# A change to a kernel

A Trainium2 kernel in Tile for eight cores. Each change is traced through the code before it is run; then its result is given, and at the end why.

## The inputs

From the reference program:

~~~python
kernel_name = 'mk_early_fusion_d1_tok_img1024_r4_64d3b9'
~~~

The reference program's inputs, by name, type and shape, before any split over the cores:

~~~text
x: bfloat16 [8, 512, 256, 4]
txt: bfloat16 [8, 77, 256]
L0_tok_weight: bfloat16 [256, 4]
L0_tok_weighted_sum: bfloat16 [256, 256]
L0_attn_in_proj_weight: bfloat16 [768, 256]
L0_attn_in_proj_bias: bfloat16 [768]
L0_attn_logit_scale: bfloat16 [16, 1, 1]
L0_attn_head_scale: bfloat16 [16, 1, 1]
L0_attn_out_w: bfloat16 [256, 256]
L0_attn_out_b: bfloat16 [256]
L0_ffn_gamma1: bfloat16 [256]
L0_ffn_Wq: bfloat16 [256, 256]
L0_ffn_bq: bfloat16 [256]
L0_ffn_Wdown: bfloat16 [256, 64]
L0_ffn_bdown: bfloat16 [64]
L0_ffn_Wup: bfloat16 [64, 512]
L0_ffn_bup: bfloat16 [512]
L0_ffn_Wo: bfloat16 [256, 256]
L0_ffn_bo: bfloat16 [256]
L0_ffn_gamma2: bfloat16 [256]
L0_ffn_Wg: bfloat16 [256, 8]
L0_ffn_bg: bfloat16 [8]
L0_ffn_We: bfloat16 [8, 256, 256]
~~~

## The kernel

This version passes the check below.

~~~python
import math
import numpy as np
import ml_dtypes
import concourse.bass as bass
import concourse.tile as tile
from concourse import mybir
F32 = mybir.dt.float32
BF16 = mybir.dt.bfloat16
AF = mybir.ActivationFunctionType
OP = mybir.AluOpType
AX = mybir.AxisListType
NEG = -1.0e30
NT = 5
SKEW = 3
GROUPS = [list(range(8))]
def input_shard_spec():
    return {"x": (None, ("core_a", "core_b", "hbm"), None, None)}
def _const_table():
    t = np.zeros((128, 128 + 128 + 64), np.float32)
    t[:, 0:128] = np.eye(128)
    t[:, 128:256] = 1.0
    p = np.arange(128)
    n4 = (p % 32) // 8
    par = (p % 32) // 16
    for c in range(4):
        t[:, 256 + c] = (n4 == c) * 1.0
        t[:, 272 + c] = np.where(n4 == c, 0.0, NEG)
    for c in range(2):
        t[:, 288 + c] = (par == c) * 1.0
        t[:, 304 + c] = np.where(par == c, 0.0, NEG)
    return t.astype(ml_dtypes.bfloat16)
def kernel(tc, ins, outs):
    nc = tc.nc
    out = outs[0]
    x = ins["x"]
    txt = ins["txt"]
    from contextlib import ExitStack
    with ExitStack() as st:
        cp = st.enter_context(tc.tile_pool(name="consts", bufs=1))
        wk = st.enter_context(tc.tile_pool(name="work", bufs=3))
        dp = st.enter_context(tc.tile_pool(name="dram", bufs=5, space=bass.MemoryType.DRAM))
        pt = st.enter_context(tc.tile_pool(name="ptr", bufs=2, space=bass.MemoryType.PSUM))
        pm = st.enter_context(tc.tile_pool(name="pmm", bufs=3, space=bass.MemoryType.PSUM))
        ps = st.enter_context(tc.tile_pool(name="psc", bufs=2, space=bass.MemoryType.PSUM))
        pa = st.enter_context(tc.tile_pool(name="pav", bufs=1, space=bass.MemoryType.PSUM))
        def ct(shape, dt, name):
            return cp.tile(shape, dt, name=name)
        def wt(shape, dt, name, bufs=None):
            return wk.tile(shape, dt, name=name, tag=name)
        def psum_t():
            return pt.tile([128, 1024], BF16, name="trp", tag="trp")
        def psum_m():
            return pm.tile([128, 512], F32, name="mmp", tag="mmp")
        nc.scalar.preload_act_table_set("natural_log_exp_and_others")
        pid = nc.sync.partition_id()
        cst = ct([128, 320], BF16, "cst")
        ctab = nc.inline_tensor(_const_table(), name="ctab")
        nc.sync.dma_start(cst[:], ctab[:])
        ident = cst[:, 0:128]
        ones = cst[:, 128:256]
        ht = [ct([128, 256], BF16, "htxt")]
        nc.gpsimd.memset(ht[0][:], 0.0)
        start = nc.s_assert_within(pid * 10 - (pid // 7) * 3, 0, 67)
        nc.sync.dma_start(ht[0][0:80, :], txt[:, bass.ds(start, 10), :].rearrange("b n f -> n b f"))
        win_raw = ct([128, 6, 256], BF16, "win_raw")
        nc.sync.dma_start(win_raw[:], ins["L0_attn_in_proj_weight"][:, :].rearrange("(c p) f -> p c f", p=128))
        xs = []
        for tt in range(4):
            xt = ct([128, 1024], BF16, f"x{tt}")
            for n in range(16):
                pass
            nc.sync.dma_start(
                xt[:],
                x[:, tt * 16:(tt + 1) * 16, :, :].rearrange("b n i d -> n b (i d)"),
            )
            xs.append(xt)
        ws_raw = ct([128, 2, 256], BF16, "ws_raw")
        nc.sync.dma_start(ws_raw[:], ins["L0_tok_weighted_sum"][:, :].rearrange("(c p) i -> p c i", p=128))
        tw_raw = ct([128, 2, 4], BF16, "tw_raw")
        nc.sync.dma_start(tw_raw[:], ins["L0_tok_weight"][:, :].rearrange("(c p) d -> p c d", p=128))
        wout_raw = ct([128, 2, 256], BF16, "wout_raw")
        nc.sync.dma_start(wout_raw[:], ins["L0_attn_out_w"][:, :].rearrange("(c p) f -> p c f", p=128))
        w2 = ct([128, 2, 768], BF16, "w2")
        nc.sync.dma_start(w2[:, :, 0:256], ins["L0_ffn_Wq"][:, :].rearrange("(c p) f -> p c f", p=128))
        wdown_raw = ct([128, 2, 64], BF16, "wdown_raw")
        nc.sync.dma_start(wdown_raw[:], ins["L0_ffn_Wdown"][:, :].rearrange("(c p) f -> p c f", p=128))
        wup = ct([64, 512], BF16, "wup")
        nc.sync.dma_start(wup[:], ins["L0_ffn_Wup"][:, :])
        wo = ct([128, 2, 256], BF16, "wo")
        nc.sync.dma_start(wo[:], ins["L0_ffn_Wo"][:, :].rearrange("(c p) f -> p c f", p=128))
        wg = ct([128, 2, 8], BF16, "wg")
        nc.sync.dma_start(wg[:], ins["L0_ffn_Wg"][:, :].rearrange("(c p) e -> p c e", p=128))
        we = ct([128, 8, 2, 256], BF16, "we")
        nc.sync.dma_start(we[:], ins["L0_ffn_We"][:, :, :].rearrange("e (c p) f -> p e c f", p=128))
        brow = ct([128, 2056], BF16, "brow")
        nc.gpsimd.memset(brow[:], 0.0)
        def rowload(dst, name, n):
            nc.gpsimd.dma_start(dst, ins[name][:].rearrange("(a f) -> a f", a=1))
        rowload(brow[0:1, 0:768], "L0_attn_in_proj_bias", 768)
        rowload(brow[0:1, 768:1024], "L0_attn_out_b", 256)
        rowload(brow[0:1, 1024:1280], "L0_ffn_bq", 256)
        rowload(brow[0:1, 1792:2048], "L0_ffn_bo", 256)
        rowload(brow[0:1, 2048:2056], "L0_ffn_bg", 8)
        bup = ct([1, 512], BF16, "bup")
        rowload(bup[:], "L0_ffn_bup", 512)
        bdown = ct([64, 1], BF16, "bdown")
        nc.gpsimd.dma_start(bdown[:], ins["L0_ffn_bdown"][:].rearrange("(p a) -> p a", a=1))
        gam_raw = ct([128, 4], BF16, "gam_raw")
        nc.gpsimd.dma_start(gam_raw[:, 0:2], ins["L0_ffn_gamma1"][:].rearrange("(c p) -> p c", p=128))
        nc.gpsimd.dma_start(gam_raw[:, 2:4], ins["L0_ffn_gamma2"][:].rearrange("(c p) -> p c", p=128))
        hs_raw = ct([1, 32], BF16, "hs_raw")
        nc.gpsimd.dma_start(hs_raw[:, 0:16], ins["L0_attn_head_scale"][:, :, :].rearrange("h a b -> (a b) h"))
        nc.gpsimd.dma_start(hs_raw[:, 16:32], ins["L0_attn_logit_scale"][:, :, :].rearrange("h a b -> (a b) h"))
        gam = ct([128, 4], F32, "gam")
        nc.vector.tensor_copy(gam[:], gam_raw[:])
        kc = ct([128, 4], F32, "kc")
        nc.vector.memset(kc[:, 0:1], 1e-5)
        nc.vector.memset(kc[:, 1:2], 1e-11)
        nc.vector.memset(kc[:, 2:3], 1e-6)
        hb = psum_m()
        nc.tensor.matmul(hb[:, 0:32], lhsT=ones[0:1, :], rhs=hs_raw[0:1, :], start=True, stop=True)
        lsadd = ct([128, 32], F32, "lsadd")
        LN17 = 0.5 * 17.0 * math.log(2.0)
        nc.vector.tensor_scalar(lsadd[:, 0:16], hb[:, 16:32], math.log(1.0 / 0.01), LN17, OP.min, OP.add)
        nc.vector.memset(lsadd[:, 16:32], LN17)
        hsb = ct([128, 16], F32, "hsb")
        nc.vector.tensor_copy(hsb[:], hb[:, 0:16])
        winT = ct([128, 2, 768], BF16, "winT")
        for kk in range(2):
            tp = psum_t()
            for r in range(6):
                nc.tensor.transpose(tp[:, r * 128:(r + 1) * 128], win_raw[:, r, kk * 128:(kk + 1) * 128], ident)
            if kk == 0:
                nc.scalar.copy(winT[:, kk, :], tp[:, 0:768])
            else:
                nc.vector.tensor_copy(winT[:, kk, :], tp[:, 0:768])
        tw = ct([128, 2, 4], F32, "tw")
        nc.vector.tensor_copy(tw[:], tw_raw[:])
        diag = ct([128, 2, 4, 128], BF16, "diag")
        for oc in range(2):
            for d in range(4):
                nc.vector.tensor_scalar(diag[:, oc, d, :], ident, tw[:, oc, d:d + 1], None, OP.mult)
        wtok = ct([128, 2, 4, 256], BF16, "wtok")
        for ih in range(2):
            for oc in range(2):
                mp = psum_m()
                nc.tensor.matmul(mp[:], lhsT=ws_raw[:, oc, ih * 128:(ih + 1) * 128],
                                 rhs=diag[:, oc].rearrange("p d o -> p (d o)"), start=True, stop=True)
                dst = wtok[:, ih, :, oc * 128:(oc + 1) * 128]
                src = mp[:].rearrange("p (d o) -> p d o", d=4)
                if oc == 0:
                    nc.scalar.copy(dst, src)
                else:
                    nc.vector.tensor_copy(dst, src)
        woutT = ct([128, 2, 256], BF16, "woutT")
        tp = psum_t()
        for kk in range(2):
            for r in range(2):
                nc.tensor.transpose(tp[:, kk * 256 + r * 128:kk * 256 + (r + 1) * 128],
                                    wout_raw[:, r, kk * 128:(kk + 1) * 128], ident)
        nc.scalar.copy(woutT[:].rearrange("p c f -> p (c f)"), tp[:, 0:512])
        tp = psum_t()
        wdT = ct([64, 256], BF16, "wdT")
        for kk in range(2):
            nc.tensor.transpose(tp[0:64, kk * 128:(kk + 1) * 128], wdown_raw[:, kk, :], ident)
        nc.vector.tensor_copy(wdT[:], tp[0:64, 0:256])
        for kk in range(2):
            mp = psum_m()
            nc.tensor.matmul(mp[:], lhsT=wdT[:, kk * 128:(kk + 1) * 128], rhs=wup[:], start=True, stop=True)
            v4 = mp[:].rearrange("p (h t d) -> p t h d", t=2, d=16)
            nc.scalar.copy(w2[:, kk, 256:768].rearrange("p (t h d) -> p t h d", t=2, d=16), v4)
        mp = psum_m()
        nc.tensor.matmul(mp[0:1, :], lhsT=bdown[:], rhs=wup[:], start=True, stop=False)
        nc.tensor.matmul(mp[0:1, :], lhsT=ones[0:1, 0:1], rhs=bup[:], start=False, stop=True)
        nc.scalar.copy(brow[0:1, 1280:1792].rearrange("p (t h d) -> p t h d", t=2, d=16),
                       mp[0:1, :].rearrange("p (h t d) -> p t h d", t=2, d=16))
        NB = 3
        qkp1, qkp2, vp1, vb2 = [], [], [], []
        for b in range(NB):
            t1 = ct([128, 32, 32], BF16, f"qkp1_{b}")
            nc.gpsimd.tensor_copy(t1[:, 0:16, 16:32], cst[:, 256:272].unsqueeze(1).to_broadcast([128, 16, 16]))
            nc.gpsimd.tensor_copy(t1[:, 16:32, 16:32], cst[:, 272:288].unsqueeze(1).to_broadcast([128, 16, 16]))
            qkp1.append(t1)
            t2 = ct([128, 32, 32], BF16, f"qkp2_{b}")
            nc.gpsimd.tensor_copy(t2[:, 0:16, 16:32], cst[:, 288:304].unsqueeze(1).to_broadcast([128, 16, 16]))
            nc.gpsimd.tensor_copy(t2[:, 16:32, 16:32], cst[:, 304:320].unsqueeze(1).to_broadcast([128, 16, 16]))
            qkp2.append(t2)
            t3 = ct([128, 16, 18], BF16, f"vp1_{b}")
            nc.gpsimd.memset(t3[:], 1.0)
            vp1.append(t3)
            t4 = ct([128, 16, 18], BF16, f"vb2_{b}")
            nc.gpsimd.memset(t4[:], 1.0)
            vb2.append(t4)
        def transpose256(src, dst, scale=None):
            tp = psum_t()
            for kk in range(2):
                nc.tensor.transpose(tp[:, kk * 128:(kk + 1) * 128], src[:, kk * 128:(kk + 1) * 128], ident)
            if scale is None:
                nc.scalar.copy(dst[:].rearrange("p c t -> p (c t)"), tp[:, 0:256])
            else:
                for kk in range(2):
                    nc.scalar.activation(dst[:, kk, :], tp[:, kk * 128:(kk + 1) * 128], AF.Copy,
                                         scale=scale[:, kk:kk + 1])
        def softmax_av(S, Vt, scale, name):
            mx = wt([128, 16], F32, name + "mx")
            S3 = S[:].rearrange("p (a m) -> p a m", a=16)
            nc.vector.reduce_max(mx[:], S3, axis=AX.X)
            sm = wt([128, 16, 32], F32, name + "sm")
            nc.vector.tensor_tensor(sm[:], S3, mx[:].unsqueeze(2).to_broadcast([128, 16, 32]), OP.subtract)
            p = wt([128, 16, 32], BF16, name + "p")
            nc.scalar.activation(p[:], sm[:], AF.Exp, scale=scale)
            pT = wt([128, 16, 32], BF16, name + "pT")
            nc.vector.transpose(pT[:].rearrange("p a m -> p (a m)"), p[:].rearrange("p a m -> p (a m)"))
            av = pa.tile([128, 512], F32, name="avp", tag="avp")
            av3 = av[:, 0:16 * 20].rearrange("p (a d) -> p a d", d=20)
            for a in range(16):
                for j in range(4):
                    sl = slice(32 * j, 32 * j + 32)
                    nc.tensor.matmul(av3[sl, a, 0:17], lhsT=pT[sl, a, :], rhs=Vt[sl, a, 0:17],
                                     start=True, stop=True)
            rec = wt([128, 16], F32, name + "rec")
            nc.vector.reciprocal(rec[:], av3[:, :, 16])
            o = wt([128, 16, 16], BF16, name + "o")
            nc.vector.tensor_tensor(o[:], av3[:, :, 0:16], rec[:].unsqueeze(2).to_broadcast([128, 16, 16]), OP.mult)
            return o
        def proj(lhs, rhs, bias, mp, lo, n):
            o = mp[:, lo:lo + n]
            nc.tensor.matmul(o, lhsT=ones, rhs=bias, start=True, stop=False)
            for kk in range(2):
                nc.tensor.matmul(o, lhsT=lhs[:, kk, :], rhs=rhs(kk), start=False, stop=kk == 1)
        def rstd_act(dst, var, bias, scale):
            nc.scalar.activation(dst, var, AF.Ln, bias=bias, scale=scale)
            nc.scalar.activation(dst, dst, AF.Exp, scale=-0.5)
        def run(t):
            b = t % NB
            if t == 0:
                hsb_t = ht[0]
                h = wt([128, 256], F32, "h")
                nc.vector.tensor_copy(h[:], ht[0][:])
                hin = h
            else:
                xr = xs[t - 1][:].rearrange("p (i d) -> p d i", d=4)
                tp = psum_t()
                xT = wt([128, 8, 128], BF16, "xT")
                for ih in range(2):
                    for d in range(4):
                        c = ih * 4 + d
                        nc.tensor.transpose(tp[:, c * 128:(c + 1) * 128], xr[:, d, ih * 128:(ih + 1) * 128], ident)
                nc.scalar.copy(xT[:, 0:4, :].rearrange("p c t -> p (c t)"), tp[:, 0:512])
                nc.vector.tensor_copy(xT[:, 4:8, :].rearrange("p c t -> p (c t)"), tp[:, 512:1024])
                hp = psum_m()
                for c in range(8):
                    nc.tensor.matmul(hp[:, 0:256], lhsT=xT[:, c, :], rhs=wtok[:, c // 4, c % 4, :],
                                     start=c == 0, stop=c == 7)
                h = wt([128, 256], F32, "h")
                nc.scalar.copy(h[:], hp[:, 0:256])
            yield
            bs = wt([128, 6], F32, "bs1")
            nc.vector.bn_stats(bs[:], h[:])
            mv = wt([128, 2], F32, "mv1")
            nc.vector.bn_aggr(mv[:], bs[:])
            rs = wt([128, 1], F32, "rs1")
            rstd_act(rs[:], mv[:, 1:2], kc[:, 0:1], 1.0)
            xn = wt([128, 256], BF16, "xn1")
            nc.vector.tensor_scalar(xn[:], h[:], mv[:, 0:1], rs[:], OP.subtract, OP.mult)
            xnT = wt([128, 2, 128], BF16, "xnT1")
            transpose256(xn, xnT)
            yield
            qk = psum_m()
            proj(xnT, lambda kk: winT[:, kk, 0:512], brow[:, 0:512], qk, 0, 512)
            vv = psum_m()
            proj(xnT, lambda kk: winT[:, kk, 512:768], brow[:, 512:768], vv, 0, 256)
            nc.vector.tensor_tensor(vp1[b][:, :, 0:16], vv[:, 0:256].rearrange("p (h d) -> p h d", d=16),
                                    hsb[:].unsqueeze(2).to_broadcast([128, 16, 16]), OP.mult)
            yield
            sq = wt([128, 32, 16], F32, "sq")
            nc.scalar.activation(sq[:].rearrange("p h d -> p (h d)"), qk[:], AF.Square)
            ssq = wt([128, 32], F32, "ssq")
            nc.vector.reduce_sum(ssq[:], sq[:], axis=AX.X)
            nc.vector.tensor_scalar(ssq[:], ssq[:], 1e-24, None, OP.max)
            lnq = wt([128, 32], F32, "lnq")
            nc.scalar.activation(lnq[:], ssq[:], AF.Ln, scale=float(2 ** 17))
            nc.vector.scalar_tensor_tensor(lnq[:], lnq[:], -0.5, lsadd[:], OP.mult, OP.add)
            rn = wt([128, 32], F32, "rn")
            nc.scalar.activation(rn[:], lnq[:], AF.Exp)
            nc.vector.tensor_tensor(qkp1[b][:, :, 0:16], qk[:].rearrange("p (h d) -> p h d", d=16),
                                    rn[:].unsqueeze(2).to_broadcast([128, 32, 16]), OP.mult)
            qkT = wt([128, 32, 32], BF16, "qkT1")
            nc.vector.transpose(qkT[:].rearrange("p h t -> p (h t)"), qkp1[b][:].rearrange("p h c -> p (h c)"))
            yield
            S = ps.tile([128, 512], F32, name="sp", tag="sp")
            for hh in range(16):
                for j in range(4):
                    sl = slice(32 * j, 32 * j + 32)
                    nc.tensor.matmul(S[sl, hh * 32:(hh + 1) * 32], lhsT=qkT[sl, hh, :], rhs=qkT[sl, 16 + hh, :],
                                     start=True, stop=True)
            yield
            o1 = softmax_av(S, vp1[b], 1.0, "a1")
            yield
            oT = wt([128, 2, 128], BF16, "oT1")
            transpose256(o1[:].rearrange("p h d -> p (h d)"), oT)
            ap = psum_m()
            proj(oT, lambda kk: woutT[:, kk, :], brow[:, 768:1024], ap, 0, 256)
            h2 = wt([128, 256], F32, "h2")
            nc.vector.tensor_tensor(h2[:], ap[:, 0:256], h[:], OP.add)
            yield
            bs2 = wt([128, 6], F32, "bs2")
            nc.vector.bn_stats(bs2[:], h2[:])
            mv2 = wt([128, 2], F32, "mv2")
            nc.vector.bn_aggr(mv2[:], bs2[:])
            r2 = wt([128, 2], F32, "r2")
            nc.scalar.activation(r2[:, 0:1], mv2[:, 1:2], AF.Ln, bias=kc[:, 0:1])
            nc.scalar.activation(r2[:, 1:2], mv2[:, 1:2], AF.Ln, bias=kc[:, 1:2], scale=1.0 + 1e-6)
            nc.scalar.activation(r2[:], r2[:], AF.Exp, scale=-0.5)
            xf = wt([128, 256], F32, "xf")
            nc.vector.tensor_scalar(xf[:], h2[:], mv2[:, 0:1], r2[:, 0:1], OP.subtract, OP.mult)
            h1 = wt([128, 256], BF16, "h1")
            nc.vector.tensor_scalar(h1[:], h2[:], mv2[:, 0:1], r2[:, 1:2], OP.subtract, OP.mult)
            yield
            h1T = wt([128, 2, 128], BF16, "h1T")
            transpose256(h1, h1T, gam[:, 0:2])
            qk2 = psum_m()
            proj(h1T, lambda kk: w2[:, kk, 0:512], brow[:, 1024:1536], qk2, 0, 512)
            v2 = psum_m()
            proj(h1T, lambda kk: w2[:, kk, 512:768], brow[:, 1536:1792], v2, 0, 256)
            nc.scalar.copy(qkp2[b][:, :, 0:16], qk2[:].rearrange("p (h d) -> p h d", d=16))
            v2s = wt([128, 256], BF16, "v2s")
            nc.scalar.copy(v2s[:], v2[:, 0:256])
            vd = dp.tile([16, 8, 256], BF16, name="vd", tag="vd")
            nc.sync.dma_start(vd[:].rearrange("i q f -> q i f"), v2s[:])
            nc.sync.dma_start(vb2[b][:, :, 0:16], vd[:].rearrange("i q (g d) -> (q g) i d", d=16))
            yield
            qkT2 = wt([128, 2, 16, 2, 16], BF16, "qkT2")
            for s_ in range(2):
                nc.vector.transpose(qkT2[:, s_].rearrange("p i t h -> p h t i"),
                                    qkp2[b][:, s_ * 16:(s_ + 1) * 16, :])
            S2 = ps.tile([128, 512], F32, name="sp", tag="sp")
            for i in range(16):
                for j in range(4):
                    sl = slice(32 * j, 32 * j + 32)
                    nc.tensor.matmul(S2[sl, i * 32:(i + 1) * 32], lhsT=qkT2[sl, 0, i].rearrange("p t h -> p (t h)"),
                                     rhs=qkT2[sl, 1, i].rearrange("p t h -> p (t h)"), start=True, stop=True)
            yield
            o2 = softmax_av(S2, vb2[b], 0.25, "a2")
            yield
            o2r = wt([128, 256], BF16, "o2r")
            od = dp.tile([16, 8, 256], BF16, name="od", tag="od")
            nc.sync.dma_start(od[:].rearrange("i q (g d) -> (q g) i d", d=16), o2[:])
            nc.sync.dma_start(o2r[:], od[:].rearrange("i q f -> q i f"))
            yield
            o2T = wt([128, 2, 128], BF16, "o2T")
            transpose256(o2r, o2T)
            wp = psum_m()
            proj(o2T, lambda kk: wo[:, kk, :], brow[:, 1792:2048], wp, 0, 256)
            x2 = wt([128, 256], F32, "x2")
            nc.vector.tensor_tensor(x2[:], wp[:, 0:256], xf[:], OP.add)
            yield
            sq2 = wt([128, 256], F32, "sq2")
            ss2 = wt([128, 1], F32, "ss2")
            nc.scalar.activation(sq2[:], x2[:], AF.Square, accum_out=ss2[:])
            r3 = wt([128, 1], F32, "r3")
            rstd_act(r3[:], ss2[:], kc[:, 2:3], 1.0 / 256.0)
            h3 = wt([128, 256], BF16, "h3")
            nc.vector.tensor_scalar(h3[:], x2[:], r3[:], None, OP.mult)
            yield
            h3T = wt([128, 2, 128], BF16, "h3T")
            transpose256(h3, h3T, gam[:, 2:4])
            gp = psum_m()
            proj(h3T, lambda kk: wg[:, kk, :], brow[:, 2048:2056], gp, 0, 8)
            gm = wt([128, 1], F32, "gm")
            nc.vector.reduce_max(gm[:], gp[:, 0:8], axis=AX.X, negate=True)
            ge = wt([128, 8], F32, "ge")
            gs = wt([128, 1], F32, "gs")
            nc.scalar.activation(ge[:], gp[:, 0:8], AF.Exp, bias=gm[:], accum_out=gs[:])
            gr = wt([128, 1], F32, "gr")
            nc.vector.reciprocal(gr[:], gs[:])
            gt = wt([128, 8], BF16, "gt")
            nc.vector.tensor_scalar(gt[:], ge[:], gr[:], None, OP.mult)
            yield
            gb = wt([128, 8, 128], BF16, "gb")
            for half in range(2):
                gbp = psum_m()
                for e4 in range(4):
                    e = half * 4 + e4
                    nc.tensor.matmul(gbp[:, e4 * 128:(e4 + 1) * 128], lhsT=gt[:, e:e + 1].to_broadcast([128, 128]),
                                     rhs=ident, start=True, stop=True)
                nc.scalar.copy(gb[:, half * 4:half * 4 + 4, :].rearrange("p e t -> p (e t)"), gbp[:])
            hg = wt([128, 2, 8, 128], BF16, "hg")
            for kk in range(2):
                nc.vector.tensor_tensor(hg[:, kk], gb[:], h3T[:, kk:kk + 1, :].to_broadcast([128, 8, 128]), OP.mult)
            base = wt([128, 256], F32, "base")
            nc.gpsimd.tensor_tensor(base[:], h2[:], x2[:], OP.add)
            yield
            mo = psum_m()
            for e in range(8):
                for kk in range(2):
                    nc.tensor.matmul(mo[:, 0:256], lhsT=hg[:, kk, e, :], rhs=we[:, e, kk, :],
                                     start=e == 0 and kk == 0, stop=e == 7 and kk == 1)
            res = wt([128, 256], BF16, "res")
            nc.vector.tensor_tensor(res[:], mo[:, 0:256], base[:], OP.add)
            yield
            every = ct([128, 8, 256], BF16, f"every{t}")
            with tc.collective(replica_groups=GROUPS, shared_outs=[every[:]], sems=1) as cc:
                (recv,) = cc.sems
                inc = cc.remote_dma_broadcast_einops(every[:], res[:], remote_sem=recv, repeat="R p f -> S p R f")
                cc.wait_inc(recv, inc, acquire=[every[:]])
            for r in range(8):
                if t > 0:
                    n0 = r * 64 + (t - 1) * 16
                    nc.sync.dma_start(out[:, n0:n0 + 16, :].rearrange("b n f -> n b f"), every[:, r, :])
                elif r < 7:
                    n0 = 512 + r * 10
                    nc.sync.dma_start(out[:, n0:n0 + 10, :].rearrange("b n f -> n b f"), every[0:80, r, :])
                else:
                    nc.sync.dma_start(out[:, 582:589, :].rearrange("b n f -> n b f"), every[24:80, r, :])
        gens = [run(t) for t in range(NT)]
        NS = 18
        order = sorted([(s_ + SKEW * t, t, s_) for t in range(NT) for s_ in range(NS)])
        for _, t, s_ in order:
            next(gens[t], None)
~~~

## The check

Each version is built for the chip and then run in the instruction-level simulator with its race detector on. The run must end, and the outputs must be finite and agree with the reference within bounds. A version can fail by a data race, a semaphore race, a deadlock, NaN or inf, wrong values, a read of memory that it has not written, or a refusal by the build. The simulator fills memory that was never written with NaN and refuses most reads of bytes that still belong to an earlier tile. Tile gives a tile its slot at its first write; tiles of one tag take their slots in the order in which the code first writes them, while other ready work may be reordered; a deadlock over slots is found when the kernel is built.

## Change 1, to the kernel above

~~~diff
--- before.py
+++ after.py
@@ -16,7 +16,7 @@
 def input_shard_spec():
     return {"x": (None, ("core_a", "core_b", "hbm"), None, None)}
 def _const_table():
-    t = np.zeros((128, 128 + 128 + 64), np.float32)
+    t = np.zeros((128, 128 + 128 + 64 + 256), np.float32)
     t[:, 0:128] = np.eye(128)
     t[:, 128:256] = 1.0
     p = np.arange(128)
@@ -28,6 +28,9 @@
     for c in range(2):
         t[:, 288 + c] = (par == c) * 1.0
         t[:, 304 + c] = np.where(par == c, 0.0, NEG)
+    for c in range(2):
+        for h in range(16):
+            t[h, 320 + c * 128:320 + (c + 1) * 128] = (h == c * 8 + p // 16) * 1.0
     return t.astype(ml_dtypes.bfloat16)
 def kernel(tc, ins, outs):
     nc = tc.nc
@@ -38,6 +41,7 @@
     with ExitStack() as st:
         cp = st.enter_context(tc.tile_pool(name="consts", bufs=1))
         wk = st.enter_context(tc.tile_pool(name="work", bufs=3))
+        ev = st.enter_context(tc.tile_pool(name="evd", bufs=1, space=bass.MemoryType.DRAM))
         dp = st.enter_context(tc.tile_pool(name="dram", bufs=5, space=bass.MemoryType.DRAM))
         pt = st.enter_context(tc.tile_pool(name="ptr", bufs=2, space=bass.MemoryType.PSUM))
         pm = st.enter_context(tc.tile_pool(name="pmm", bufs=3, space=bass.MemoryType.PSUM))
@@ -53,7 +57,7 @@
             return pm.tile([128, 512], F32, name="mmp", tag="mmp")
         nc.scalar.preload_act_table_set("natural_log_exp_and_others")
         pid = nc.sync.partition_id()
-        cst = ct([128, 320], BF16, "cst")
+        cst = ct([128, 576], BF16, "cst")
         ctab = nc.inline_tensor(_const_table(), name="ctab")
         nc.sync.dma_start(cst[:], ctab[:])
         ident = cst[:, 0:128]
@@ -62,69 +66,81 @@
         nc.gpsimd.memset(ht[0][:], 0.0)
         start = nc.s_assert_within(pid * 10 - (pid // 7) * 3, 0, 67)
         nc.sync.dma_start(ht[0][0:80, :], txt[:, bass.ds(start, 10), :].rearrange("b n f -> n b f"))
+        def rows128(name):
+            return ins[name][:, :].rearrange("(c p) f -> p c f", p=128)
+        def rowload(eng, dst, src):
+            eng.dma_start(dst, src.rearrange("(a f) -> a f", a=1))
+        def colload(eng, dst, src):
+            eng.dma_start(dst, src.rearrange("(c p) -> p c", p=128))
         win_raw = ct([128, 6, 256], BF16, "win_raw")
-        nc.sync.dma_start(win_raw[:], ins["L0_attn_in_proj_weight"][:, :].rearrange("(c p) f -> p c f", p=128))
+        ws_raw = ct([128, 2, 256], BF16, "ws_raw")
+        tw_raw = ct([128, 2, 4], BF16, "tw_raw")
+        wout_raw = ct([128, 2, 256], BF16, "wout_raw")
+        w2 = ct([128, 2, 768], BF16, "w2")
+        wdown_raw = ct([128, 2, 64], BF16, "wdown_raw")
+        wup_raw = ct([65, 512], BF16, "wup_raw")
+        wo = ct([128, 2, 256], BF16, "wo")
+        wg = ct([128, 2, 8], BF16, "wg")
+        we = ct([128, 8, 2, 256], BF16, "we")
+        brow = ct([128, 1288], BF16, "brow")
+        obrow = ct([128, 512], BF16, "obrow")
+        bvc = ct([128, 2], BF16, "bvc")
+        bdown = ct([65, 1], BF16, "bdown")
+        gam_raw = ct([128, 4], BF16, "gam_raw")
+        ls_raw = ct([1, 16], BF16, "ls_raw")
+        hs_col = ct([16, 1], BF16, "hs_col")
         xs = []
         for tt in range(4):
-            xt = ct([128, 1024], BF16, f"x{tt}")
-            for n in range(16):
-                pass
-            nc.sync.dma_start(
-                xt[:],
-                x[:, tt * 16:(tt + 1) * 16, :, :].rearrange("b n i d -> n b (i d)"),
-            )
-            xs.append(xt)
-        ws_raw = ct([128, 2, 256], BF16, "ws_raw")
-        nc.sync.dma_start(ws_raw[:], ins["L0_tok_weighted_sum"][:, :].rearrange("(c p) i -> p c i", p=128))
-        tw_raw = ct([128, 2, 4], BF16, "tw_raw")
-        nc.sync.dma_start(tw_raw[:], ins["L0_tok_weight"][:, :].rearrange("(c p) d -> p c d", p=128))
-        wout_raw = ct([128, 2, 256], BF16, "wout_raw")
-        nc.sync.dma_start(wout_raw[:], ins["L0_attn_out_w"][:, :].rearrange("(c p) f -> p c f", p=128))
-        w2 = ct([128, 2, 768], BF16, "w2")
-        nc.sync.dma_start(w2[:, :, 0:256], ins["L0_ffn_Wq"][:, :].rearrange("(c p) f -> p c f", p=128))
-        wdown_raw = ct([128, 2, 64], BF16, "wdown_raw")
-        nc.sync.dma_start(wdown_raw[:], ins["L0_ffn_Wdown"][:, :].rearrange("(c p) f -> p c f", p=128))
-        wup = ct([64, 512], BF16, "wup")
-        nc.sync.dma_start(wup[:], ins["L0_ffn_Wup"][:, :])
-        wo = ct([128, 2, 256], BF16, "wo")
-        nc.sync.dma_start(wo[:], ins["L0_ffn_Wo"][:, :].rearrange("(c p) f -> p c f", p=128))
-        wg = ct([128, 2, 8], BF16, "wg")
-        nc.sync.dma_start(wg[:], ins["L0_ffn_Wg"][:, :].rearrange("(c p) e -> p c e", p=128))
-        we = ct([128, 8, 2, 256], BF16, "we")
+            xs.append(ct([128, 1024], BF16, f"x{tt}"))
+        def xload(tt):
+            nc.sync.dma_start(xs[tt][:], x[:, tt * 16:(tt + 1) * 16, :, :].rearrange("b n i d -> n b (i d)"))
+        nc.gpsimd.memset(brow[:], 0.0)
+        nc.gpsimd.memset(obrow[:], 0.0)
+        nc.gpsimd.memset(bdown[:], 1.0)
+        nc.scalar.dma_start(win_raw[:], rows128("L0_attn_in_proj_weight"))
+        nc.scalar.dma_start(ws_raw[:], rows128("L0_tok_weighted_sum"))
+        nc.scalar.dma_start(tw_raw[:], rows128("L0_tok_weight"))
+        xload(0)
+        rowload(nc.gpsimd, brow[0:1, 0:512], ins["L0_attn_in_proj_bias"][0:512])
+        nc.gpsimd.dma_start(ls_raw[:], ins["L0_attn_logit_scale"][:, :, :].rearrange("h a b -> (a b) h"))
+        nc.gpsimd.dma_start(hs_col[:], ins["L0_attn_head_scale"][:, :, :].rearrange("h a b -> h (a b)"))
+        nc.sync.dma_start(wout_raw[:], rows128("L0_attn_out_w"))
+        xload(1)
+        rowload(nc.gpsimd, obrow[0:1, 0:256], ins["L0_attn_out_b"][:])
+        colload(nc.gpsimd, bvc[:], ins["L0_attn_in_proj_bias"][512:768])
+        nc.sync.dma_start(w2[:, :, 0:256], rows128("L0_ffn_Wq"))
+        nc.sync.dma_start(wdown_raw[:], rows128("L0_ffn_Wdown"))
+        nc.sync.dma_start(wup_raw[0:64, :], ins["L0_ffn_Wup"][:, :])
+        nc.gpsimd.dma_start(bdown[0:64, :], ins["L0_ffn_bdown"][:].rearrange("(p a) -> p a", a=1))
+        rowload(nc.gpsimd, wup_raw[64:65, :], ins["L0_ffn_bup"][:])
+        rowload(nc.gpsimd, brow[0:1, 512:768], ins["L0_ffn_bq"][:])
+        colload(nc.gpsimd, gam_raw[:, 0:2], ins["L0_ffn_gamma1"][:])
+        xload(2)
+        nc.sync.dma_start(wo[:], rows128("L0_ffn_Wo"))
+        xload(3)
+        nc.sync.dma_start(wg[:], rows128("L0_ffn_Wg"))
         nc.sync.dma_start(we[:], ins["L0_ffn_We"][:, :, :].rearrange("e (c p) f -> p e c f", p=128))
-        brow = ct([128, 2056], BF16, "brow")
-        nc.gpsimd.memset(brow[:], 0.0)
-        def rowload(dst, name, n):
-            nc.gpsimd.dma_start(dst, ins[name][:].rearrange("(a f) -> a f", a=1))
-        rowload(brow[0:1, 0:768], "L0_attn_in_proj_bias", 768)
-        rowload(brow[0:1, 768:1024], "L0_attn_out_b", 256)
-        rowload(brow[0:1, 1024:1280], "L0_ffn_bq", 256)
-        rowload(brow[0:1, 1792:2048], "L0_ffn_bo", 256)
-        rowload(brow[0:1, 2048:2056], "L0_ffn_bg", 8)
-        bup = ct([1, 512], BF16, "bup")
-        rowload(bup[:], "L0_ffn_bup", 512)
-        bdown = ct([64, 1], BF16, "bdown")
-        nc.gpsimd.dma_start(bdown[:], ins["L0_ffn_bdown"][:].rearrange("(p a) -> p a", a=1))
-        gam_raw = ct([128, 4], BF16, "gam_raw")
-        nc.gpsimd.dma_start(gam_raw[:, 0:2], ins["L0_ffn_gamma1"][:].rearrange("(c p) -> p c", p=128))
-        nc.gpsimd.dma_start(gam_raw[:, 2:4], ins["L0_ffn_gamma2"][:].rearrange("(c p) -> p c", p=128))
-        hs_raw = ct([1, 32], BF16, "hs_raw")
-        nc.gpsimd.dma_start(hs_raw[:, 0:16], ins["L0_attn_head_scale"][:, :, :].rearrange("h a b -> (a b) h"))
-        nc.gpsimd.dma_start(hs_raw[:, 16:32], ins["L0_attn_logit_scale"][:, :, :].rearrange("h a b -> (a b) h"))
+        colload(nc.gpsimd, gam_raw[:, 2:4], ins["L0_ffn_gamma2"][:])
+        rowload(nc.gpsimd, brow[0:1, 1280:1288], ins["L0_ffn_bg"][:])
+        rowload(nc.gpsimd, obrow[0:1, 256:512], ins["L0_ffn_bo"][:])
         gam = ct([128, 4], F32, "gam")
-        nc.vector.tensor_copy(gam[:], gam_raw[:])
         kc = ct([128, 4], F32, "kc")
         nc.vector.memset(kc[:, 0:1], 1e-5)
         nc.vector.memset(kc[:, 1:2], 1e-11)
         nc.vector.memset(kc[:, 2:3], 1e-6)
-        hb = psum_m()
-        nc.tensor.matmul(hb[:, 0:32], lhsT=ones[0:1, :], rhs=hs_raw[0:1, :], start=True, stop=True)
+        LN17 = 0.5 * 17.0 * math.log(2.0)
         lsadd = ct([128, 32], F32, "lsadd")
-        LN17 = 0.5 * 17.0 * math.log(2.0)
-        nc.vector.tensor_scalar(lsadd[:, 0:16], hb[:, 16:32], math.log(1.0 / 0.01), LN17, OP.min, OP.add)
-        nc.vector.memset(lsadd[:, 16:32], LN17)
-        hsb = ct([128, 16], F32, "hsb")
-        nc.vector.tensor_copy(hsb[:], hb[:, 0:16])
+        hsT = ct([128, 2], F32, "hsT")
+        def prep_ls():
+            hb = psum_m()
+            nc.tensor.matmul(hb[:, 0:16], lhsT=ones[0:1, :], rhs=ls_raw[0:1, :], start=True, stop=True)
+            nc.vector.tensor_scalar(lsadd[:, 0:16], hb[:, 0:16], math.log(1.0 / 0.01), LN17, OP.min, OP.add)
+            nc.gpsimd.memset(lsadd[:, 16:32], LN17)
+            hb = psum_m()
+            for c in range(2):
+                nc.tensor.matmul(hb[:, c:c + 1], lhsT=cst[0:16, 320 + c * 128:320 + (c + 1) * 128], rhs=hs_col[:],
+                                 start=True, stop=True)
+            nc.vector.tensor_copy(hsT[:], hb[:, 0:2])
         winT = ct([128, 2, 768], BF16, "winT")
         for kk in range(2):
             tp = psum_t()
@@ -134,46 +150,64 @@
                 nc.scalar.copy(winT[:, kk, :], tp[:, 0:768])
             else:
                 nc.vector.tensor_copy(winT[:, kk, :], tp[:, 0:768])
-        tw = ct([128, 2, 4], F32, "tw")
-        nc.vector.tensor_copy(tw[:], tw_raw[:])
-        diag = ct([128, 2, 4, 128], BF16, "diag")
-        for oc in range(2):
-            for d in range(4):
-                nc.vector.tensor_scalar(diag[:, oc, d, :], ident, tw[:, oc, d:d + 1], None, OP.mult)
         wtok = ct([128, 2, 4, 256], BF16, "wtok")
-        for ih in range(2):
+        def prep_tok():
+            tw = ct([128, 2, 4], F32, "tw")
+            nc.vector.tensor_copy(tw[:], tw_raw[:])
+            diag = ct([128, 2, 4, 128], BF16, "diag")
             for oc in range(2):
+                for d in range(4):
+                    nc.vector.tensor_scalar(diag[:, oc, d, :], ident, tw[:, oc, d:d + 1], None, OP.mult)
+            for ih in range(2):
+                for oc in range(2):
+                    mp = psum_m()
+                    nc.tensor.matmul(mp[:], lhsT=ws_raw[:, oc, ih * 128:(ih + 1) * 128],
+                                     rhs=diag[:, oc].rearrange("p d o -> p (d o)"), start=True, stop=True)
+                    dst = wtok[:, ih, :, oc * 128:(oc + 1) * 128]
+                    src = mp[:].rearrange("p (d o) -> p d o", d=4)
+                    if oc == 0:
+                        nc.scalar.copy(dst, src)
+                    else:
+                        nc.vector.tensor_copy(dst, src)
+        woutT = ct([128, 2, 256], BF16, "woutT")
+        obb = ct([128, 256], F32, "obb")
+        def prep_out():
+            tp = psum_t()
+            for kk in range(2):
+                for r in range(2):
+                    nc.tensor.transpose(tp[:, kk * 256 + r * 128:kk * 256 + (r + 1) * 128],
+                                        wout_raw[:, r, kk * 128:(kk + 1) * 128], ident)
+            for kk in range(2):
+                nc.scalar.activation(woutT[:, kk, :], tp[:, kk * 256:(kk + 1) * 256], AF.Copy, scale=hsT[:, kk:kk + 1])
+            mp = psum_m()
+            for kk in range(2):
+                nc.tensor.matmul(mp[:, 0:256], lhsT=bvc[:, kk:kk + 1].to_broadcast([128, 128]), rhs=woutT[:, kk, :],
+                                 start=kk == 0, stop=False)
+            nc.tensor.matmul(mp[:, 0:256], lhsT=ones, rhs=obrow[:, 0:256], start=False, stop=True)
+            nc.scalar.copy(obb[:], mp[:, 0:256])
+        wup = ct([65, 2, 16, 16], BF16, "wup")
+        wup2 = wup[:].rearrange("p t h d -> p (t h d)")
+        bob = ct([128, 256], F32, "bob")
+        def prep_kv():
+            nc.gpsimd.tensor_copy(wup[:], wup_raw[:].rearrange("p (h t d) -> p t h d", t=2, d=16))
+            nc.gpsimd.tensor_copy(gam[:, 0:2], gam_raw[:, 0:2])
+            tp = psum_t()
+            wdT = ct([64, 256], BF16, "wdT")
+            for kk in range(2):
+                nc.tensor.transpose(tp[0:64, kk * 128:(kk + 1) * 128], wdown_raw[:, kk, :], ident)
+            nc.scalar.copy(wdT[:], tp[0:64, 0:256])
+            for kk in range(2):
                 mp = psum_m()
-                nc.tensor.matmul(mp[:], lhsT=ws_raw[:, oc, ih * 128:(ih + 1) * 128],
-                                 rhs=diag[:, oc].rearrange("p d o -> p (d o)"), start=True, stop=True)
-                dst = wtok[:, ih, :, oc * 128:(oc + 1) * 128]
-                src = mp[:].rearrange("p (d o) -> p d o", d=4)
-                if oc == 0:
-                    nc.scalar.copy(dst, src)
-                else:
-                    nc.vector.tensor_copy(dst, src)
-        woutT = ct([128, 2, 256], BF16, "woutT")
-        tp = psum_t()
-        for kk in range(2):
-            for r in range(2):
-                nc.tensor.transpose(tp[:, kk * 256 + r * 128:kk * 256 + (r + 1) * 128],
-                                    wout_raw[:, r, kk * 128:(kk + 1) * 128], ident)
-        nc.scalar.copy(woutT[:].rearrange("p c f -> p (c f)"), tp[:, 0:512])
-        tp = psum_t()
-        wdT = ct([64, 256], BF16, "wdT")
-        for kk in range(2):
-            nc.tensor.transpose(tp[0:64, kk * 128:(kk + 1) * 128], wdown_raw[:, kk, :], ident)
-        nc.vector.tensor_copy(wdT[:], tp[0:64, 0:256])
-        for kk in range(2):
+                nc.tensor.matmul(mp[:], lhsT=wdT[:, kk * 128:(kk + 1) * 128], rhs=wup2[0:64, :], start=True, stop=True)
+                nc.scalar.copy(w2[:, kk, 256:768], mp[:])
             mp = psum_m()
-            nc.tensor.matmul(mp[:], lhsT=wdT[:, kk * 128:(kk + 1) * 128], rhs=wup[:], start=True, stop=True)
-            v4 = mp[:].rearrange("p (h t d) -> p t h d", t=2, d=16)
-            nc.scalar.copy(w2[:, kk, 256:768].rearrange("p (t h d) -> p t h d", t=2, d=16), v4)
-        mp = psum_m()
-        nc.tensor.matmul(mp[0:1, :], lhsT=bdown[:], rhs=wup[:], start=True, stop=False)
-        nc.tensor.matmul(mp[0:1, :], lhsT=ones[0:1, 0:1], rhs=bup[:], start=False, stop=True)
-        nc.scalar.copy(brow[0:1, 1280:1792].rearrange("p (t h d) -> p t h d", t=2, d=16),
-                       mp[0:1, :].rearrange("p (h t d) -> p t h d", t=2, d=16))
+            nc.tensor.matmul(mp[0:1, :], lhsT=bdown[:], rhs=wup2, start=True, stop=True)
+            nc.scalar.copy(brow[0:1, 768:1280], mp[0:1, :])
+        def prep_bo():
+            mp = psum_m()
+            nc.tensor.matmul(mp[:, 0:256], lhsT=ones, rhs=obrow[:, 256:512], start=True, stop=True)
+            nc.scalar.copy(bob[:], mp[:, 0:256])
+            nc.gpsimd.tensor_copy(gam[:, 2:4], gam_raw[:, 2:4])
         NB = 3
         qkp1, qkp2, vp1, vb2 = [], [], [], []
         for b in range(NB):
@@ -225,9 +259,10 @@
             return o
         def proj(lhs, rhs, bias, mp, lo, n):
             o = mp[:, lo:lo + n]
-            nc.tensor.matmul(o, lhsT=ones, rhs=bias, start=True, stop=False)
-            for kk in range(2):
-                nc.tensor.matmul(o, lhsT=lhs[:, kk, :], rhs=rhs(kk), start=False, stop=kk == 1)
+            if bias is not None:
+                nc.tensor.matmul(o, lhsT=ones, rhs=bias, start=True, stop=False)
+            for kk in range(2):
+                nc.tensor.matmul(o, lhsT=lhs[:, kk, :], rhs=rhs(kk), start=bias is None and kk == 0, stop=kk == 1)
         def rstd_act(dst, var, bias, scale):
             nc.scalar.activation(dst, var, AF.Ln, bias=bias, scale=scale)
             nc.scalar.activation(dst, dst, AF.Exp, scale=-0.5)
@@ -269,9 +304,8 @@
             qk = psum_m()
             proj(xnT, lambda kk: winT[:, kk, 0:512], brow[:, 0:512], qk, 0, 512)
             vv = psum_m()
-            proj(xnT, lambda kk: winT[:, kk, 512:768], brow[:, 512:768], vv, 0, 256)
-            nc.vector.tensor_tensor(vp1[b][:, :, 0:16], vv[:, 0:256].rearrange("p (h d) -> p h d", d=16),
-                                    hsb[:].unsqueeze(2).to_broadcast([128, 16, 16]), OP.mult)
+            proj(xnT, lambda kk: winT[:, kk, 512:768], None, vv, 0, 256)
+            nc.scalar.copy(vp1[b][:, :, 0:16], vv[:, 0:256].rearrange("p (h d) -> p h d", d=16))
             yield
             sq = wt([128, 32, 16], F32, "sq")
             nc.scalar.activation(sq[:].rearrange("p h d -> p (h d)"), qk[:], AF.Square)
@@ -297,12 +331,14 @@
             yield
             o1 = softmax_av(S, vp1[b], 1.0, "a1")
             yield
+            hob = wt([128, 256], F32, "hob")
+            nc.gpsimd.tensor_tensor(hob[:], h[:], obb[:], OP.add)
             oT = wt([128, 2, 128], BF16, "oT1")
             transpose256(o1[:].rearrange("p h d -> p (h d)"), oT)
             ap = psum_m()
-            proj(oT, lambda kk: woutT[:, kk, :], brow[:, 768:1024], ap, 0, 256)
+            proj(oT, lambda kk: woutT[:, kk, :], None, ap, 0, 256)
             h2 = wt([128, 256], F32, "h2")
-            nc.vector.tensor_tensor(h2[:], ap[:, 0:256], h[:], OP.add)
+            nc.vector.tensor_tensor(h2[:], ap[:, 0:256], hob[:], OP.add)
             yield
             bs2 = wt([128, 6], F32, "bs2")
             nc.vector.bn_stats(bs2[:], h2[:])
@@ -313,16 +349,17 @@
             nc.scalar.activation(r2[:, 1:2], mv2[:, 1:2], AF.Ln, bias=kc[:, 1:2], scale=1.0 + 1e-6)
             nc.scalar.activation(r2[:], r2[:], AF.Exp, scale=-0.5)
             xf = wt([128, 256], F32, "xf")
-            nc.vector.tensor_scalar(xf[:], h2[:], mv2[:, 0:1], r2[:, 0:1], OP.subtract, OP.mult)
+            nc.gpsimd.tensor_scalar(xf[:], h2[:], mv2[:, 0:1], r2[:, 0:1], OP.subtract, OP.mult)
+            nc.gpsimd.tensor_tensor(xf[:], xf[:], bob[:], OP.add)
             h1 = wt([128, 256], BF16, "h1")
             nc.vector.tensor_scalar(h1[:], h2[:], mv2[:, 0:1], r2[:, 1:2], OP.subtract, OP.mult)
             yield
             h1T = wt([128, 2, 128], BF16, "h1T")
             transpose256(h1, h1T, gam[:, 0:2])
             qk2 = psum_m()
-            proj(h1T, lambda kk: w2[:, kk, 0:512], brow[:, 1024:1536], qk2, 0, 512)
+            proj(h1T, lambda kk: w2[:, kk, 0:512], brow[:, 512:1024], qk2, 0, 512)
             v2 = psum_m()
-            proj(h1T, lambda kk: w2[:, kk, 512:768], brow[:, 1536:1792], v2, 0, 256)
+            proj(h1T, lambda kk: w2[:, kk, 512:768], brow[:, 1024:1280], v2, 0, 256)
             nc.scalar.copy(qkp2[b][:, :, 0:16], qk2[:].rearrange("p (h d) -> p h d", d=16))
             v2s = wt([128, 256], BF16, "v2s")
             nc.scalar.copy(v2s[:], v2[:, 0:256])
@@ -351,7 +388,7 @@
             o2T = wt([128, 2, 128], BF16, "o2T")
             transpose256(o2r, o2T)
             wp = psum_m()
-            proj(o2T, lambda kk: wo[:, kk, :], brow[:, 1792:2048], wp, 0, 256)
+            proj(o2T, lambda kk: wo[:, kk, :], None, wp, 0, 256)
             x2 = wt([128, 256], F32, "x2")
             nc.vector.tensor_tensor(x2[:], wp[:, 0:256], xf[:], OP.add)
             yield
@@ -366,7 +403,7 @@
             h3T = wt([128, 2, 128], BF16, "h3T")
             transpose256(h3, h3T, gam[:, 2:4])
             gp = psum_m()
-            proj(h3T, lambda kk: wg[:, kk, :], brow[:, 2048:2056], gp, 0, 8)
+            proj(h3T, lambda kk: wg[:, kk, :], brow[:, 1280:1288], gp, 0, 8)
             gm = wt([128, 1], F32, "gm")
             nc.vector.reduce_max(gm[:], gp[:, 0:8], axis=AX.X, negate=True)
             ge = wt([128, 8], F32, "ge")
@@ -387,34 +424,38 @@
                 nc.scalar.copy(gb[:, half * 4:half * 4 + 4, :].rearrange("p e t -> p (e t)"), gbp[:])
             hg = wt([128, 2, 8, 128], BF16, "hg")
             for kk in range(2):
-                nc.vector.tensor_tensor(hg[:, kk], gb[:], h3T[:, kk:kk + 1, :].to_broadcast([128, 8, 128]), OP.mult)
+                eng = (nc.vector, nc.gpsimd)[kk]
+                eng.tensor_tensor(hg[:, kk], gb[:], h3T[:, kk:kk + 1, :].to_broadcast([128, 8, 128]), OP.mult)
             base = wt([128, 256], F32, "base")
             nc.gpsimd.tensor_tensor(base[:], h2[:], x2[:], OP.add)
             yield
             mo = psum_m()
-            for e in range(8):
-                for kk in range(2):
+            for kk in range(2):
+                for e in range(8):
                     nc.tensor.matmul(mo[:, 0:256], lhsT=hg[:, kk, e, :], rhs=we[:, e, kk, :],
                                      start=e == 0 and kk == 0, stop=e == 7 and kk == 1)
             res = wt([128, 256], BF16, "res")
             nc.vector.tensor_tensor(res[:], mo[:, 0:256], base[:], OP.add)
             yield
-            every = ct([128, 8, 256], BF16, f"every{t}")
+            np_ = 16 if t > 0 else 10
+            every = ev.tile([8, 8, np_, 256], BF16, name=f"every{t}")
             with tc.collective(replica_groups=GROUPS, shared_outs=[every[:]], sems=1) as cc:
                 (recv,) = cc.sems
-                inc = cc.remote_dma_broadcast_einops(every[:], res[:], remote_sem=recv, repeat="R p f -> S p R f")
+                inc = cc.remote_dma_broadcast_einops(every[:], res[0:np_ * 8, :], remote_sem=recv,
+                                                     repeat="R (n b) f -> S b R n f", sizes={"b": 8})
                 cc.wait_inc(recv, inc, acquire=[every[:]])
-            for r in range(8):
-                if t > 0:
-                    n0 = r * 64 + (t - 1) * 16
-                    nc.sync.dma_start(out[:, n0:n0 + 16, :].rearrange("b n f -> n b f"), every[:, r, :])
-                elif r < 7:
-                    n0 = 512 + r * 10
-                    nc.sync.dma_start(out[:, n0:n0 + 10, :].rearrange("b n f -> n b f"), every[0:80, r, :])
-                else:
-                    nc.sync.dma_start(out[:, 582:589, :].rearrange("b n f -> n b f"), every[24:80, r, :])
+            if t > 0:
+                o4 = out[:, 0:512, :].rearrange("b (r m) f -> b r m f", r=8)[:, :, (t - 1) * 16:t * 16, :]
+                nc.sync.dma_start(o4.rearrange("b r m f -> b r (m f)"), every[:].rearrange("b r n f -> b r (n f)"))
+            else:
+                o4 = out[:, 512:582, :].rearrange("b (r m) f -> b r (m f)", r=7)
+                nc.sync.dma_start(o4, every[:, 0:7].rearrange("b r n f -> b r (n f)"))
+                nc.sync.dma_start(out[:, 582:589, :], every[:, 7, 3:10, :])
         gens = [run(t) for t in range(NT)]
+        preps = {(0, 0): [prep_ls], (0, 2): [prep_tok], (0, 5): [prep_out], (0, 7): [prep_kv, prep_bo]}
         NS = 18
         order = sorted([(s_ + SKEW * t, t, s_) for t in range(NT) for s_ in range(NS)])
         for _, t, s_ in order:
+            for f in preps.get((t, s_), []):
+                f()
             next(gens[t], None)
~~~

### Trace

1. The hunks, in diff order.
 - `_const_table` and `cst` grow from 320 to 576 columns. Rows 0 to 15 of columns 320 to 575 hold a one-hot head table.
 - A DRAM pool `ev` with `bufs=1` is added.
 - Loads are reordered over sync, scalar and gpsimd. `brow` shrinks to 1288 columns; `obrow`, `bvc`, `wup_raw`, `ls_raw` and `hs_col` are new; `bdown` becomes 65 rows.
 - Setup becomes `prep_ls`, `prep_tok`, `prep_out`, `prep_kv` and `prep_bo`, using tags `mmp` and `trp`.
 - `proj` accepts a missing bias. `vp1` is a plain copy. `hob` is new. `xf` and half of `hg` move to gpsimd. The expert loop is swapped.
 - `every` becomes a DRAM tile `[8, 8, np_, 256]`, with a new einops string and fewer output DMAs.
 - `preps` calls the setup functions between stages.

2. Does the one-hot table spread head scales correctly? The entry is `(h == c * 8 + p // 16)`. For c=1, p=127, h is 8+7=15; for c=0, p=0, h is 0. The matmul takes `cst[0:16, ...]` as [16,128] and `hs_col` as [16,1], so `hb[p, c]` is the scale of the head owning feature c*128+p. Columns end at 320+256=576, the new width. The second `start=True` clears bits over the bank, but the Trainium skill's PSUM page states that bits are cleared, not data, and neither column is added to later. Both values survive to `hsT`.

3. Is moving the scale and the value bias past attention exact? `av3` divides by the sum in column 16, which is still 1.0 in `vp1` since the copy touches `0:16` only. Normalised weights sum to one, so the value bias passes through unchanged, then is scaled per head. `woutT` is scaled per partition by `hsT[:, kk:kk+1]`, where partition plus kk is the feature (h d). `obb` accumulates `bvc` times the scaled `woutT`, then `ones` times `obrow[:, 0:256]`. Its flags are start at kk=0, then False, then stop. `obrow` is zeroed in all 128 rows before row 0 is loaded, so the ones product gives `out_b` exactly once. `hob` = h + obb, then h2 = ap + hob. The algebra agrees; only the place of bf16 rounding differs.

4. Are the `brow` indices consistent? 0:512 is the q,k bias; 512:768 is bq; 768:1280 is written by `prep_kv`; 1280:1288 is bg. The second projection reads 512:1024, meaning bq plus the t=0 half, and 1024:1280, the t=1 half. The gate reads 1280:1288. `wo` passes None, and bo arrives through `bob`, added into `xf`. In the old code `xf` was read only by `x2`, so the sum is the same.

5. Is the (h t d) permutation kept? `wup[:]` is [65,2,16,16], copied from `wup_raw` viewed as "p t h d". Hence `wup2` columns are already (t h d), and `w2[:, kk, 256:768]` takes a plain copy. For the bias row, K=65: rows 0 to 63 of `bdown` are loaded, row 64 keeps the memset 1.0, and row 64 of `wup_raw` is bup. All 65 rows of both are written, so no NaN enters. `wup2` is only a view made before the first write; the write in `prep_kv` precedes both matmuls.

6. Are prepared values written before their first reader? Key = stage + 3t.
 - `prep_ls` at (0,0): `lsadd` is read at stage 3.
 - `prep_tok` at key 2: `wtok` is first read by t=1 stage 0 at key 3.
 - `prep_out` at key 5: `woutT` and `obb` are read by t=0 stage 6.
 - `prep_kv` and `prep_bo` at key 7, before stage 7: `bob` is read there, `w2` and `gam[:, 0:2]` at stage 8, `gam[:, 2:4]` later.
 Middle tile t=2 reaches stage 6 at key 12 and the last tile later still. Every read follows in program order, and Tile adds the waits.

7. Can inserted `mmp` tiles wedge three slots? The tile crossing a yield is `qk`, written at stage 2 and last read at stage 3. `prep_tok` runs before t=0's `qk` exists. At key 5, t=0's `qk` was consumed at key 3, and t=1's is written after the prep. At key 7, t=1's was consumed at key 6, and t=2's comes at key 8. Each prep tile is drained inside its function, so slots rotate freely. For key 5 to 6 the live order is qk(1), vv(1), ap(0), exactly three slots, with qk's reader emitted before any fourth. No cycle arises. `trp` users also drain locally.

8. Are moved operations legal on gpsimd? The page bars PSUM. `hob` reads h and obb; `xf` reads h2, mv2, r2, then bob; `hg[:, 1]` reads gb and h3T; `gam` and `wup` copies read SBUF. None of these is PSUM, and the pointer scalars are both F32. The in-place `xf` add keeps the same partitions per core. The bf16 [128,8,128] broadcast is an ordinary free-dimension step of zero. Scalar's new `vp1` copy reads PSUM and writes SBUF.

9. Does the swapped expert loop flag correctly? First trip kk=0, e=0 has start; a middle trip kk=1, e=0 has neither; last kk=1, e=7 has stop. One group of 16, so `mo` is complete.

10. The remote write: `res[0:np_ * 8, :]` is 128 rows, or 80 for t=0, as "(n b)", with b=8. Partition = n*8+b, matching the load "b n ... -> n b". The target "S b R n f" per destination is [8, 8, np_, 256], the tile's shape. Is the SBUF side walked b first, with n stepping eight partitions in a later dimension? The Trainium skill's DMA page warns that such a pattern mis-addresses. The kernel gives a source of plain rows and a string; how the helper lays out the descriptors is in lines not printed. The printed source operand itself has partitions in dimension 0, so no fault is shown, but this stays open.

11. Do output indices match? t=4: `o4` takes m 48:64 of each r, rows r*64+48 onward, the same as the old n0. t=0: rows 512+r*10 for r<7; then 582:589 from `every[:, 7, 3:10, :]`, the old partitions 24:80 divided by 8. Core 7's start is 70-3=67, so its entry 3 is text row 70. Merging (m f) and (n f) is contiguous on both sides. Every row 0 to 588 is written once.

12. Can `every` be reused or read early? `every0` to `every4` in `ev` are five separate tiles, each under its own name, the convention `ct` already relies on for its names. Each is received once, and the reads follow `cc.wait_inc(recv, inc, acquire=[every[:]])`. Only received sections are read: all eight R for t>0, and np_=10 at t=0. SBUF sheds five 4 KiB tiles and gains little, so space is not tight.

13. Weighing: no printed line yields a wrong value, an unwritten read or a slot cycle. The riskiest new access is the remote write of `res` into DRAM `every`. Its ordering is closed by `cc.wait_inc(...)`, while its layout depends on the helper honouring the string. The forecast is a pass, with mis-addressing or a build refusal at that call as the residual risk.

Verdict before the run: it passes the check (chance of passing: 77 in 100).

### Result

The version passed the check.

## Why change 1 passed

A near version read memory that it had not written, or went out of bounds:

~~~text
concourse.bass_interp.WorkerFailure: Worker process crashed during simulation: 1 (exit code 1), 2 (exit code 1), 3 (exit code 1), 4 (exit code 1), 5 (exit code 1), 6 (exit code 1), 7 (exit code 1), 8 (exit code 1)
Worker 1 raised RuntimeError: Attempt to read data for sbuf tensor obb_222 (id: 37) accessed memory that's uninitialized
(The other workers' errors are in this exception's `raised`, and on stderr.)
~~~

From that version to this one (the hunks that bear on the fault; 8 others are left out):

~~~diff
--- before.py
+++ after.py
@@ -321,6 +307,4 @@
             proj(xnT, lambda kk: winT[:, kk, 512:768], None, vv, 0, 256)
             nc.scalar.copy(vp1[b][:, :, 0:16], vv[:, 0:256].rearrange("p (h d) -> p h d", d=16))
-            hob = wt([128, 256], F32, "hob")
-            nc.gpsimd.tensor_tensor(hob[:], h[:], obb[:], OP.add)
             yield
             sq = wt([128, 32, 16], F32, "sq")
@@ -348,4 +332,6 @@
             o1 = softmax_av(S, vp1[b], 1.0, "a1")
             yield
+            hob = wt([128, 256], F32, "hob")
+            nc.gpsimd.tensor_tensor(hob[:], h[:], obb[:], OP.add)
             oT = wt([128, 2, 128], BF16, "oT1")
             transpose256(o1[:].rearrange("p h d -> p (h d)"), oT)
@@ -467,5 +453,5 @@
                 nc.sync.dma_start(out[:, 582:589, :], every[:, 7, 3:10, :])
         gens = [run(t) for t in range(NT)]
-        preps = {(0, 0): [prep_ls], (0, 2): [prep_tok], (0, 5): [prep_out], (0, 7): [prep_kv], (0, 10): [prep_bo]}
+        preps = {(0, 0): [prep_ls], (0, 2): [prep_tok], (0, 5): [prep_out], (0, 7): [prep_kv, prep_bo]}
         NS = 18
         order = sorted([(s_ + SKEW * t, t, s_) for t in range(NT) for s_ in range(NS)])
~~~

The change's weakest place is setup moved into the stage schedule: each constant must be written, in the order the code traces, before its first reader. `prep_out` writes `obb` through `nc.scalar.copy(obb[:], mp[:, 0:256])`. The table `(0, 5): [prep_out]` calls it at key 5, just before tile 0's stage 5. The only reader, `nc.gpsimd.tensor_tensor(hob[:], h[:], obb[:], OP.add)`, sits in stage 6, so tile 0 reads at key 6 and tile 1 at key 9.

In the near version that reader stood in stage 2, after the `vp1` copy. Tile 0 traced it at key 2, three keys before any write, so there was no earlier writer for a dependency to order it after. The message says `obb_222` was read while "uninitialized"; it does not name the reader, but `hob` is the only printed one.

The near version also put `prep_bo` at `(0, 10)`, while `xf` reads `bob` in stage 7, which would be the same fault later (not run). This version calls it at `(0, 7)`, before that stage's body.

The deciding rule, that a read needs a write traced before it, comes from the code's order and the message. The kernel before the change had no `obb`: it added the output bias inside `proj` from `brow`, whose writes the code traces before any tile's first stage.

The trace in hindsight. Step 6 decided it: its keys recount correctly, with `obb` written at 5 and read at 6, and `bob` written and read at 7 in that order. Step 7 counted slots only up to key 8. At key 12 the code writes `wp` (tile 0) and `ap` (tile 2) before tile 3's readers of `qk`, so `ap` is a fourth `mmp` tile there; the successful build shows that it is no deadlock. Step 10 rested on the unprinted broadcast helper and said so. The run settles that doubt for the simulator: the layout gave right values. It settles nothing about the helper's descriptors on a chip.

To carry over. When setup code is moved into callbacks inside a staggered stage schedule, compute for each constant the key of its write and of its earliest reader in any tile, and check that the write is traced first.
